# A change to a kernel

A Trainium2 kernel in raw Bass. Each change is traced through the code before it is run; then its result is given, and at the end why.

## The inputs

From the reference program:

~~~python
kernel_name = 'mk_adaln_d1_jaxref_r8_272dc4'
~~~

The reference program's inputs, by name, type and shape:

~~~text
L0_attn_x: float32 [8, 256, 256]
L0_attn_rms1_w: float32 [256]
L0_attn_rms2_w: float32 [256]
L0_attn_Wq: float32 [256, 1536]
L0_attn_Wk: float32 [256, 1536]
L0_attn_Wv: float32 [256, 3072]
L0_attn_Wa: float32 [256, 32]
L0_attn_Wb: float32 [256, 32]
L0_attn_Wg: float32 [256, 3072]
L0_attn_dt_bias: float32 [32]
L0_attn_A_log: float32 [32]
L0_attn_conv_q_w: float32 [1536, 4]
L0_attn_conv_k_w: float32 [1536, 4]
L0_attn_conv_v_w: float32 [3072, 4]
L0_attn_gnorm_w: float32 [96]
L0_attn_Wo: float32 [3072, 256]
L0_attn_W1: float32 [256, 704]
L0_attn_W3: float32 [256, 704]
L0_attn_W2: float32 [704, 256]
L0_ffn_gate_w: float32 [256, 8]
L0_ffn_w1: float32 [8, 256, 128]
L0_ffn_b1: float32 [8, 128]
L0_ffn_w2: float32 [8, 128, 256]
L0_ffn_b2: float32 [8, 256]
L0_ffn_shared_w1: float32 [256, 256]
L0_ffn_shared_b1: float32 [256]
L0_ffn_shared_w2: float32 [256, 256]
L0_ffn_shared_b2: float32 [256]
L0_c: float32 [8, 256]
L0_wmod: float32 [256, 1536]
~~~

## The kernel

This version passes the check below. Parts that the changes do not touch are left out, as marked.

~~~python
from contextlib import ExitStack
import concourse.bass as bass
from concourse import mybir
F32 = mybir.dt.float32
BF16 = mybir.dt.bfloat16
U32 = mybir.dt.uint32
ALU = mybir.AluOpType
ACT = mybir.ActivationFunctionType
AX_X = mybir.AxisListType.X
B, T, D = 8, 256, 256
H, DK, DV = 32, 48, 96
TAPS = 4
INTER = 704
E, HID = 8, 128
SH = 2 * HID
P = 128
KT = D // P
CH = T // P
QH = 4
NQ = H // QH
PAIRS = QH // 2
QV = QH * DV
# ... lines 23 to 29 stand in the diff
GT = 4
GROUPS = TILES // GT
GTOK = GT * P
MT = (INTER + P - 1) // P
# ... lines 34 to 41 stand in the diff
def wait_apart(eng, sem, value, passed):
    if isinstance(value, int):
        wait(eng, sem, value)
    else:
        eng.wait_ge(sem, value)
        eng.sem_inc(passed, 1)
def groups(eng, turn):
    turn(0)
    with eng.Fori(1, GROUPS) as g:
        turn(g)
class Chain:
    def __init__(self, eng, sem, turn=0, per=0):
        self.eng, self.sem, self.base, self.per, self.n = eng, sem, turn * per, per, 0
    def link(self, ins):
        self.n += 1
        ins.then_inc(self.sem, 1)
        self.eng.wait_ge(self.sem, self.base + self.n)
    def add(self, ins):
        self.n += 1
        ins.then_inc(self.sem, 1)
    def sync(self):
        self.eng.wait_ge(self.sem, self.base + self.n)
    def sync_apart(self, passed):
        wait_apart(self.eng, self.sem, self.base + self.n, passed)
    def close(self):
        assert self.n == self.per, (self.n, self.per)
def bc(ap, axis, n):
    v = ap.unsqueeze(axis)
    shape = list(v.shape)
    shape[axis] = n
    return v.broadcast_to(shape)
def prepare(nc, A, mem, scr):
    with ExitStack() as ctx:
        sb = lambda name, shape, dt=F32: ctx.enter_context(nc.sbuf_tensor("p1_" + name, shape, dt))
        sem = lambda name: ctx.enter_context(nc.semaphore("p1_" + name))
        ps = ctx.enter_context(nc.psum_tensor("p1_ps", [P, 8, 512], F32))
        x1 = sb("x1", [P, TILES, D])
        modb = sb("modb", [P, B, 2 * D])
        ct = sb("ct", [P, KT, B])
        cs = sb("cs", [P, KT, B])
        wmod = sb("wmod", [P, KT, 6 * D])
        mod = sb("mod", [B, 6 * D])
        sgn = sb("sgn", [B, 6 * D])
# ... lines 85 to 89 left out
        st = sb("st", [P, GT, 6])
# ... lines 91 to 107 left out
        acts, done, late, passed, passed_pool = (sem(n) for n in ("acts", "done", "late", "passed", "passed_pool"))
# ... lines 109 to 111 left out
        def _(sp):
            sp.dma_start(mem["const"][:], A["consts"]).then_inc(ld, 16)
# ... lines 114 to 125 left out
            sp.dma_start(scr["mod"], mod[:]).then_inc(mod_st, 16)
            sp.wait_ge(mod_st, 16)
            sp.dma_start(modb[:], scr["mod"][:, 0:2 * D].partition_broadcast(P)).then_inc(modb_ld, 16)
# ... lines 129 to 139 left out
        def _(pe):
# ... lines 141 to 147 left out
            def turn(g):
                pe.wait_ge(hn_ok, (g + 1) * GT)
                wait(pe, ht_ok, g * KT)
                for k in range(KT):
                    for j in range(GT):
                        last = pe.transpose(ps[:, 3 + k, j * P:(j + 1) * P], hn[:, j, k * P:(k + 1) * P],
                                            mem["const"][:, C_ID:C_ID + P])
# ... lines 155 to 158 left out
            for w in range(2):
                for g in range(GROUPS):
                    for k in range(KT):
                        last = pe.matmul(ps[H * g:H * (g + 1), w, :], wab[:, k, H * w:H * (w + 1)],
                                         mem["hT"][:, k, g * GTOK:(g + 1) * GTOK], start=(k == 0), stop=(k == KT - 1))
                last.then_inc(z_ps, 1)
            pe.wait_ge(beta_ok, 1)
            for j in range(GT):
                last = pe.transpose(ps[:, 2, j * P:(j + 1) * P], tmp["b"][:, j * P:(j + 1) * P],
                                    mem["const"][:, C_ID:C_ID + P])
            last.then_inc(bt_ps, 1)
        @block.gpsimd
        def _(pool):
            pool.memset(nh[:], -0.5).then_inc(half_ok, 1)
            pool.wait_ge(half_ok, 1)
            def turn(g):
                wait_apart(pool, var_ok, g + 1, passed_pool)
                pool.tensor_tensor(rstd[:], var[:], nh[:], ALU.pow).then_inc(rstd_ok, 1)
                wait_apart(pool, ms_ok, g + 1, passed_pool)
# ... lines 178 to 180 left out
        def _(act):
            act.wait_ge(ld, 16 * NLD)
            act.activation(cs[:], ct[:], ACT.Silu).then_inc(c_silu, 1)
            def turn(g):
                act.wait_ge(h0_ok, (g + 1) * 2)
                for j in range(GT):
                    act.activation(sq[:, j, :], mem["acc"][:, g * GT + j, :], ACT.Square,
                                   accum_out=ss[:, j:j + 1]).then_inc(ss_ok, 1)
                for k in range(KT):
                    act.wait_ge(tr_ps, g * KT + k + 1)
                    act.activation(mem["hT"][:, k, bass.ts(g, GTOK)], ps[:, 3 + k, :], ACT.Copy,
                                   scale=w1c[:, k:k + 1]).then_inc(ht_ok, 1)
# ... lines 193 to 195 left out
            act.activation(tmp["u"][:], tmp["p"][:], ACT.Exp, scale=-1.0).then_inc(u_ok, 1)
            act.wait_ge(z_ps, 2)
            act.activation(tmp["zb"][:], ps[:, 1, :], ACT.Exp, scale=-1.0).then_inc(eb_ok, 1)
            act.wait_ge(sp_ok, 1)
            act.activation(tmp["a"][:], tmp["z"][:], ACT.Exp, scale=-1.0).then_inc(a_ok, 1)
        @block.vector
        def _(v):
            c = Chain(v, dve)
            v.wait_ge(ld, 16 * NLD)
# ... lines 205 to 210 stand in the diff
            for n in (1, 4):
                c.add(v.tensor_scalar(mod[:, n * D:(n + 1) * D], mod[:, n * D:(n + 1) * D], 1.0, None, ALU.add))
            for n in (2, 5):
                c.add(v.tensor_scalar(sgn[:, n * D:(n + 1) * D], mod[:, n * D:(n + 1) * D], 0.0, 2.0, ALU.is_ge, ALU.mult))
            c.sync()
            for n in (2, 5):
                ns = slice(n * D, (n + 1) * D)
                c.link(v.tensor_scalar(sgn[:, ns], sgn[:, ns], -1.0, None, ALU.add))
                c.link(v.tensor_tensor(mod[:, ns], mod[:, ns], sgn[:, ns], ALU.mult))
                v.scalar_tensor_tensor(mod[:, ns], mod[:, ns], 0.25, sgn[:, ns], ALU.max, ALU.mult).then_inc(mod_ok, 1)
            v.wait_ge(modb_ld, 16)
            v.wait_ge(ldx, 16 * GROUPS)
            def turn(g):
                c = Chain(v, done, g, 3 * GT + 2)
                acc = mem["acc"]
# ... lines 226 to 233 left out
                for j in range(GT):
                    c.add(v.tensor_scalar(acc[:, g * GT + j, :], x1[:, g * GT + j, :], mv[:, j, 0:1], rstd[:, j:j + 1],
                                          ALU.subtract, ALU.mult))
                c.sync()
                for half, op in ((1, ALU.mult), (0, ALU.add)):
                    for b2 in range(2):
                        v2 = acc[:, bass.ds(g * GT + 2 * b2, 2), :]
                        ins = v.tensor_tensor(v2, v2, bc(modb[:, g * 2 + b2, half * D:(half + 1) * D], 1, 2), op)
                        if half:
                            c.add(ins)
                        else:
                            ins.then_inc(h0_ok, 1)
                    c.sync()
                v.wait_ge(ss_ok, (g + 1) * GT)
                v.tensor_scalar(ms[:], ss[:], 1.0 / D, RMS_EPS, ALU.mult, ALU.add).then_inc(ms_ok, 1)
                v.wait_ge(rr_ok, g + 1)
                wait(v, tr_ps, g * KT)
                for j in range(GT):
                    v.tensor_scalar(hn[:, j, :], acc[:, g * GT + j, :], rr[:, j:j + 1], None, ALU.mult).then_inc(hn_ok, 1)
# ... lines 253 to 258 left out
            v.scalar_tensor_tensor(t["p"][:], t["z"][:], -1.0, t["z"][:], ALU.mult, ALU.max).then_inc(absz_ok, 1)
# ... lines 260 to 263 left out
            c.link(v.tensor_tensor(t["zz"][:], t["u"][:], t["q"][:], ALU.mult))
            c.link(v.tensor_tensor(t["z2"][:], t["zz"][:], t["zz"][:], ALU.mult))
            c.link(v.tensor_scalar(t["p"][:], t["z2"][:], ATANH[-1], None, ALU.mult))
            for k in range(len(ATANH) - 2, 0, -1):
                c.link(v.scalar_tensor_tensor(t["p"][:], t["p"][:], ATANH[k], t["z2"][:], ALU.add, ALU.mult))
            c.link(v.scalar_tensor_tensor(t["p"][:], t["p"][:], 1.0, t["zz"][:], ALU.add, ALU.mult))
            c.link(v.scalar_tensor_tensor(t["p"][:], t["p"][:], 2.0, t["m"][:], ALU.mult, ALU.add))
            v.wait_ge(acts, 1)
            v.tensor_scalar(t["z"][:], t["p"][:], ea[:, 0:1], None, ALU.mult).then_inc(sp_ok, 1)
# ... lines 273 to 276 left out
            for n in range(2 * CH):
                v.tensor_tensor_scan(t["bc"][:, n * P:(n + 1) * P], t["a"][:, n * P:(n + 1) * P],
                                     t["zero"][:, n * P:(n + 1) * P], 1.0, ALU.mult, ALU.add).then_inc(bcum_ok, 1)
            v.wait_ge(bt_ps, 1)
            for j in range(GT):
                out = mem["beta"][:].rearrange("p (q g a) (c h) -> p a c g q h", q=NQ, g=GROUPS, c=CH)[:, j // 2, j % 2]
# ... lines 283 to 285 left out
def delta_rule(nc, A, mem, scr):
    with ExitStack() as ctx:
        sb = lambda name, shape, dt=F32: ctx.enter_context(nc.sbuf_tensor("dr_" + name, shape, dt))
        sem = lambda name: ctx.enter_context(nc.semaphore("dr_" + name))
        ps = ctx.enter_context(nc.psum_tensor("dr_ps", [P, 8, 512], F32))
        A0, A1, X0, X1, X2, CW, CX, CO = range(8)
        hb = sb("hb", [P, NB, KT, T])
        abc = sb("abc", [P, NB, QH, T])
        bcb = sb("bcb", [P, NB, PAIRS, P])
# ... lines 295 to 299 left out
        gw = sb("gw", [P, VT])
        y = sb("y", [P, 4, T])
        qk = sb("qk", [P, PAIRS, CH, 2, P])
        vT = sb("vT", [P, VT, T])
        sq = sb("sq", [P, 2, PAIRS, T])
        dec = sb("dec", [P, U, P])
        am = sb("am", [P, NB, U, 2, P])
        b16 = sb("b16", [P, NB, U, P], BF16)
# ... lines 308 to 313 stand in the diff
        kg = sb("kg", [P, NB, QH, 64])
        kqb = sb("kqb", [P, NB, PAIRS, 2, P])
        gs = sb("gs", [P, NB, CH, QV])
        w = sb("w", [P, CH, QV])
        r16 = sb("r16", [P, QV], BF16)
        S = sb("S", [P, PAIRS, 2 * DV])
        og = sb("og", [P, CH, QV])
        oT = sb("oT", [P, VT, P])
        sqo = sb("sqo", [P, QV])
        kk = sb("kk", [P, U])
        rkk = sb("rkk", [P, U])
        gam = sb("gam", [P, NB, U])
        nrm = sb("nrm", [P, NB, U])
        e2 = sb("e2", [P, NB, U])
        cj = sb("cj", [P, QH])
        mso = sb("mso", [P, QH])
        vo = sb("vo", [P, QH])
        fo = sb("fo", [P, QH])
        half = sb("half", [P, U])
        nhalf = sb("nhalf", [P, QH])
# ... lines 334 to 344 stand in the diff
        def steps(eng, turn):
            turn((0, 0), None, None, None)
            turn((1, 1), (0, 0), None, None)
            turn((2, 2), (1, 1), (0, 0), None)
            full = STEPS - 3
            loops = full // NB
            with eng.Fori(0, loops) as i:
                for m in range(NB):
                    d = i * NB + m
                    turn((d + 3, m), (d + 2, (m + 2) % NB), (d + 1, (m + 1) % NB), (d, m))
            for d in range(loops * NB, full):
                turn((d + 3, d % NB), (d + 2, (d + 2) % NB), (d + 1, (d + 1) % NB), (d, d % NB))
            d = full
            turn(None, (d + 2, (d + 2) % NB), (d + 1, (d + 1) % NB), (d, d % NB))
            turn(None, None, (d + 2, (d + 2) % NB), (d + 1, (d + 1) % NB))
            turn(None, None, None, (d + 2, (d + 2) % NB))
        C_AT = {0: [("w0", 0)], 1: [("residual", 0, 0)], 2: [("delta", 0, 0)], 3: [("residual", 0, 1)],
                4: [("delta", 0, 1)], 5: [("state_out",)], 6: [("ks",), ("mean", 0)], 7: [("w0", 1)],
                8: [("residual", 1, 0), ("gated", 0)], 9: [("delta", 1, 0), ("oT", 0)], 10: [("residual", 1, 1), ("wo", 0)],
                11: [("delta", 1, 1), ("acc", 0)], 12: [("out", 1)], 13: [("mean", 1)]}
        D_AT = {0: [("gated", 1)], 1: [("oT", 1)], 3: [("wo", 1)], 4: [("acc", 1)]}
        A_AT = {0: [("qk", 0)], 1: [("taps", 0, 0)], 2: [("taps", 0, 1), ("qk", 1), ("decays", 0)],
                3: [("taps", 1, 0)], 4: [("taps", 1, 1), ("v", 0)], 5: [("taps", 2, 0)],
                6: [("taps", 2, 1), ("norms",), ("v", 1)], 7: [("gains",), ("taps", 3, 0), ("gate", 0)],
                8: [("keys",), ("gate", 1)], 9: [("scores", 0)], 10: [("decayed", 0, 0), ("decayed", 0, 1)],
                11: [("scores", 1), ("decays", 1)], 12: [("decayed", 1, 0), ("values", 0)],
# ... lines 371 to 383 stand in the diff
            steps(eng, lambda a, b, c, d: slots(a, b, c, d, on))
# ... lines 385 to 391 stand in the diff
            sp.dma_start(wo[:], A["Wo"].rearrange("(t p) n -> p t n", p=P)).then_inc(s["c_ld"], 16)
            sp.dma_start(gw[:], A["gnorm_w"]).then_inc(s["c_ld"], 16)
            sp.wait_ge(s["set_ok"], 6)
            def weights(q):
                wait_apart(sp, s["v_ps"], q * B * 2, s["passed_sp"])
                wait_apart(sp, s["g_ps"], q * B * 2, s["passed_sp"])
                wait_apart(sp, s["v_ok"], q * B * VT, s["passed_sp"])
# ... lines 399 to 403 left out
                for wt, name in ((wv, "Wv"), (wg, "Wg")):
                    sp.dma_start(wt[:], A[name][:, bass.ds(q * QV, QV)].rearrange("(k p) n -> p k n", k=KT)
# ... lines 406 to 412 left out
            def batch(q, b):
                it = q * B + b
                m = it % NB
                if not isinstance(it, int) or it >= NB:
                    wait_apart(sp, s["g_ps"], (it - NB + 1) * 2, s["passed_sp"])
                    wait_apart(sp, s["dec_ok"], (it - NB + 1) * U, s["passed_sp"])
                    wait_apart(sp, s["kqb_ok"], (it - NB + 1) * PAIRS, s["passed_sp"])
                wait_apart(sp, s["h_ld"], it * 16, s["passed_sp"])
                wait_apart(sp, s["a_ld"], it * 16, s["passed_sp"])
                wait_apart(sp, s["b_ld"], it * 32, s["passed_sp"])
                sp.dma_start(hb[:, m], mem["hT"][:, :, bass.ts(b, T)]).then_inc(s["h_ld"], 16)
                sp.dma_start(abc[:, m], scr["a"][b, bass.ds(q * QH, QH), :].partition_broadcast(P)).then_inc(s["a_ld"], 16)
# ... lines 425 to 437 stand in the diff
            on = {n: nothing for n in PIECES}
# ... lines 439 to 461 stand in the diff
                        last = pe.matmul(ps[:, (X2, X1)[g], (u % QH) * P:(u % QH + 1) * P], tt[:, u, :], w16[:, u, :],
# ... lines 463 to 473 stand in the diff
                    last = pe.matmul(ps[:, bank, off:off + T], wt(k), hb[:, m, k, :], start=(k == 0), stop=(k == KT - 1))
                return last
            def qk_(st, n):
                it, m = st
                if n == 0:
                    pe.wait_ge(s["w_ld"], (it // B + 1) * (16 * WDMAS))
                    pe.wait_ge(s["h_ld"], (it + 1) * 16)
# ... lines 481 to 491 left out
            def norms(st):
# ... lines 493 to 495 left out
                for c in range(CH):
                    for n in range(2):
                        for a in range(PAIRS):
                            at = c * 2 * QH + n * QH + 2 * a
                            last = pe.matmul(ps[:, A1, T + at:T + at + 2], sq[:, n, a, c * P:(c + 1) * P],
                                             const[:, C_HEAD:C_HEAD + 2], start=True, stop=True)
                last.then_inc(s["n_ps"], 1)
            def gate(st, c):
# ... lines 504 to 509 left out
            def keys(st):
# ... lines 511 to 513 left out
                for a in range(PAIRS):
                    last = pe.transpose(ps[:, A1, a * P:(a + 1) * P], qk[:, a, 0, 0, :], ident)
                last.then_inc(s["kt_ps"], 1)
            def scores(st, c):
# ... lines 518 to 529 left out
            def values(st, c):
# ... lines 531 to 533 left out
                wait(pe, s["rs_ok"], (it - 1) * 2 * REFINE)
                wait(pe, s["r_ok"], it * CH + c if c else 0)
# ... lines 536 to 543 left out
            def w0(st, c):
                it, m = st
                pe.wait_ge(s["tt_ok"], ((it + 1) * LEVELS - 1) * 2 + c + 1)
                pe.wait_ge(s["r16_ok"], it + 1) if c == 0 else pe.wait_ge(s["r1h_ok"], it + 1)
                heads(CW, lambda h: tf[:, m, c * QH + h, :], rhs16[:, m, c, :], True).then_inc(s["w0_ps"], 1)
            def residual(st, c, r):
                it, m = st
                pe.wait_ge(s["w_ok"], (it * 2 + c) * (REFINE + 1) + r + 1)
                if c == 0 and r == 0:
                    pe.wait_ge(s["r_ok"], (it + 2) * CH if not isinstance(it, int) else min(it + 2, STEPS) * CH)
# ... lines 554 to 593 left out
            def wo_(st, c):
                it, m = st
                pe.wait_ge(s["oT_ok"], (it * CH + c + 1) * VT)
                for t in range(VT):
                    last = pe.matmul(ps[:, CO, 0:D], oT[:, t, :], wo[:, (it // B) * VT + t, :],
                                     start=(t == 0), stop=(t == VT - 1))
                last.then_inc(s["wo_ps"], 1)
            on.update(merge1=merge1, merge2=merge2, qk=qk_, v=v_, norms=norms, gate=gate, keys=keys, scores=scores,
                      values=values, w0=w0, residual=residual, delta=delta, out=outputs, state_out=state_out, ks=ks,
                      oT=turn_out, wo=wo_)
            pe.wait_ge(s["c_ld"], 32)
            run(pe, on)
        @block.vector
        def _(v):
            on = {n: nothing for n in PIECES}
            def merge1(st, l, g):
                it, m = st
                pe_done = (it * LEVELS + l) * 2 + g + 1
# ... lines 612 to 619 stand in the diff
                order = [(x, t) for x in range(1, TAPS) for t in tiles]
                for x, t in (order[3 * part:3 * part + 3]):
                    if x == 1:
                        v.wait_ge(s["tap0"], it * NT + base + len(tiles))
                    else:
                        v.wait_ge(s["tap"], it * NT * 3 + base * 3 + (x - 2) * len(tiles) + t - base + 1)
                    off, slot = (t - base) * T, t % (2 * PAIRS)
                    v.scalar_tensor_tensor(y[:, slot, x:T], ps[:, (A0, A1)[n % 2], off:off + T - x],
                                           cw[:, t, TAPS - 1 - x:TAPS - x], y[:, slot, x:T],
                                           ALU.mult, ALU.add).then_inc(s["tap"], 1)
            def decays(st, c):
                it, m = st
                v.wait_ge(s["a_ld"], (it + 1) * 16)
                for h in range(QH):
                    u = c * QH + h
                    v.tensor_tensor_scan(dec[:, u, :], abc[:, m, h, c * P:(c + 1) * P], ident, 0.0,
                                         ALU.mult, ALU.add).then_inc(s["dec_ok"], 1)
            def gains(st):
# ... lines 638 to 640 left out
                n4 = ps[:, A1, T:T + 2 * U].rearrange("p (c n h) -> p c n h", c=CH, n=2)
                v.tensor_scalar(kk[:].rearrange("p (c h) -> p c h", c=CH), n4[:, :, 0, :], L2_EPS, None,
                                ALU.add).then_inc(s["nk"], 1)
                v.tensor_scalar(e2[:, m].rearrange("p (c h) -> p c h", c=CH), n4[:, :, 1, :], L2_EPS, DK * RMS_EPS,
                                ALU.add, ALU.mult).then_inc(s["rk"], 1)
# ... lines 646 to 648 left out
                v.tensor_tensor(gam[:, m], rkk[:], mem["beta"][:, it, :], ALU.mult).then_inc(s["gam_ok"], 1)
            def keys(st):
                it, m = st
                v.wait_ge(s["gam_ok"], it + 1)
                v.wait_ge(s["dec_ok"], it * U + QH)
                v.tensor_tensor(cj[:], gam[:, m, 0:QH], dec[:, 0:QH, P - 1], ALU.mult).then_inc(s["cj_ok"], 1)
                v.wait_ge(s["cj_ok"], it + 1)
                v.wait_ge(s["kt_ps"], it + 1)
                v.tensor_tensor(kg[:, m], ps[:, A1, 0:QH * 64].rearrange("p (h d) -> p h d", h=QH),
                                bc(cj[:], 2, 64), ALU.mult).then_inc(s["kg_ok"], 1)
            def decayed(st, c, side):
                it, m = st
                v.wait_ge(s["dec_ok"], it * U + QH * (c + 1))
                v.wait_ge(s["kk_ps"], it * CH + c + 1)
                for a in range(PAIRS):
                    u = c * QH + 2 * a + side
                    ins = v.scalar_tensor_tensor(
                        am[:, m, u], ps[:, (A0, A1)[side], a * 2 * P:(a + 1) * 2 * P].rearrange("p (n t) -> p n t", n=2),
                        gam[:, m, u:u + 1], bc(dec[:, u, :], 1, 2), ALU.mult, ALU.mult)
                ins.then_inc(s["am_ok"], 1)
            def values(st, c):
# ... lines 670 to 672 left out
                v.tensor_tensor(rhs[:, m, c].rearrange("p (h d) -> p h d", h=QH),
                                ps[:, CX, 0:QV].rearrange("p (h d) -> p h d", h=QH),
                                bc(nrm[:, m, c * QH:(c + 1) * QH], 2, DV), ALU.mult).then_inc(s["r_ok"], 1)
# ... lines 676 to 691 left out
            def mean(st, c):
# ... lines 693 to 697 left out
                v.scalar_tensor_tensor(vo[:], mso[:], 1.0 / DV, e2[:, m, c * QH:(c + 1) * QH], ALU.mult,
                                       ALU.add).then_inc(s["vo_ok"], 1)
            def gated(st, c):
                it, m = st
                v.wait_ge(s["fo_ok"], it * CH + c + 1)
                for h in range(QH):
                    hs = slice(h * DV, (h + 1) * DV)
                    v.scalar_tensor_tensor(og[:, c, hs], ps[:, CO, hs], fo[:, h:h + 1], gs[:, m, c, hs], ALU.mult,
                                           ALU.mult).then_inc(s["og_ok"], 1)
            def acc(st, c):
                it, m = st
# ... lines 709 to 715 stand in the diff
            v.memset(S[:], 0.0).then_inc(s["set_ok"], 1)
            v.memset(mso[:], 0.0).then_inc(s["acc_ok"], 1)
            v.wait_ge(s["set_ok"], 6)
            run(v, on)
        @block.scalar
        def _(act):
            on = {n: nothing for n in PIECES}
# ... lines 723 to 730 stand in the diff
                act.copy(dst, ps[:, (X0, X2)[g], :].rearrange("p (u n) -> p u n", u=QH)).then_inc(s["tt_ok"], 1)
            def qk_(st, n):
                it, m = st
                act.wait_ge(s["qk_ps"], it * 2 + n + 1)
                wait(act, s["v_ok"], it * VT)
                for a in range(PAIRS):
                    act.activation(y[:, 2 * n + a, :], ps[:, (A0, A1)[n], a * T:(a + 1) * T], ACT.Copy,
                                   scale=cw[:, 2 * n + a, TAPS - 1:TAPS]).then_inc(s["tap0"], 1)
            def qk_silu(st, n):
                it, m = st
                wait(act, s["kk_ps"], it * CH)
                wait(act, s["kqb_ok"], it * PAIRS)
                for a in range(PAIRS):
                    act.wait_ge(s["tap"], it * NT * 3 + n * PAIRS * 3 + 2 * PAIRS + a + 1)
                    act.activation(qk[:, a, :, 1 - n, :], y[:, 2 * n + a, :].rearrange("p (c t) -> p c t", c=CH),
                                   ACT.Silu).then_inc(s["qk_ok"], 1)
                act.wait_ge(s["qk_ok"], it * 2 * PAIRS + (n + 1) * PAIRS)
                wait(act, s["n_ps"], it)
                act.activation(sq[:, 1 - n, 1, :].rearrange("p (c t) -> p c t", c=CH), qk[:, 1, :, 1 - n, :],
                               ACT.Square).then_inc(s["sq_ok"], 1)
            def v_(st, n):
# ... lines 752 to 754 left out
                for j, t in enumerate((range(2), range(2, VT))[n]):
                    act.activation(y[:, t, :], ps[:, (A0, A1)[n], j * T:(j + 1) * T], ACT.Copy,
                                   scale=cw[:, 2 * PAIRS + t, TAPS - 1:TAPS]).then_inc(s["tap0"], 1)
            def v_silu(st, n):
                it, m = st
                wait(act, s["vt_ps"], it * CH)
# ... lines 761 to 764 left out
            def gate(st, c):
                it, m = st
                act.wait_ge(s["g_ps"], it * CH + c + 1)
                wait(act, s["og_ok"], (it - NB + 1) * CH * QH)
                act.activation(gs[:, m, c, :], ps[:, A0, 0:QV], ACT.Silu).then_inc(s["gs_ok"], 1)
            def negate(st, c):
                it, m = st
                act.wait_ge(s["am_ok"], it * 4 + 2 * c + 2)
                act.activation(b16[:, m, c * QH:(c + 1) * QH, :], am[:, m, c * QH:(c + 1) * QH, 0, :], ACT.Copy,
                               scale=-1.0).then_inc(s["b16_c"], 1)
# ... lines 775 to 789 left out
            def squares(st, c):
# ... lines 791 to 797 left out
            def turn_out(st, c):
                it, m = st
                act.wait_ge(s["ot_ps"], it * CH + c + 1)
                for t in range(VT):
                    act.activation(oT[:, t, :], ps[:, CO, t * P:(t + 1) * P], ACT.Copy,
                                   scale=gw[:, t:t + 1]).then_inc(s["oT_ok"], 1)
            on.update(merge2=merge2, qk=qk_, qk_silu=qk_silu, v=v_, v_silu=v_silu, gate=gate, negate=negate, round=round_,
                      w0=w0, delta=delta, state_out=lambda st: squares(st, 0), out=squares, ks=ks, oT=turn_out)
            act.wait_ge(s["c_ld"], 32)
            run(act, on)
        @block.gpsimd
        def _(pool):
            on = {n: nothing for n in PIECES}
            def squares(st, n):
                it, m = st
                wait_apart(pool, s["n_ps"], it, s["passed_pool"])
                wait_apart(pool, s["qk_ok"], it * 2 * PAIRS + n * PAIRS + 1, s["passed_pool"])
                pool.tensor_tensor(sq[:, 1 - n, 0, :].rearrange("p (c t) -> p c t", c=CH), qk[:, 0, :, 1 - n, :],
                                   qk[:, 0, :, 1 - n, :], ALU.mult).then_inc(s["sq_ok"], 1)
            def gains(st):
                it, m = st
                wait_apart(pool, s["nk"], it + 1, s["passed_pool"])
                pool.tensor_tensor(nrm[:, m], kk[:], half[:], ALU.pow).then_inc(s["nrm_ok"], 1)
                wait_apart(pool, s["qk_ok"], (it + 1) * 2 * PAIRS, s["passed_pool"])
                wait_apart(pool, s["b_ld"], (it + 1) * 32, s["passed_pool"])
                for a in range(PAIRS):
                    pool.tensor_tensor(kqb[:, m, a], qk[:, a, 1], bc(bcb[:, m, a, :], 1, 2), ALU.mult).then_inc(s["kqb_ok"], 1)
            def select(st, c):
                it, m = st
                us = slice(c * QH, (c + 1) * QH)
                wait_apart(pool, s["b16_c"], it * CH + c + 1, s["passed_pool"])
                pool.affine_select(b16[:, m, us, :], b16[:, m, us, :], [[0, QH], [-1, P]], ALU.not_equal, 1.0, base=0,
                                   channel_multiplier=1).then_inc(s["b16_ok"], 1)
                pool.affine_select(am[:, m, us, 0, :], am[:, m, us, 0, :], [[0, QH], [-1, P]], ALU.not_equal, 1.0, base=0,
                                   channel_multiplier=1).then_inc(s["ia_ok"], 1)
            def scale(st, c):
# ... lines 834 to 840 stand in the diff
            pool.wait_ge(s["set_ok"], 6)
            run(pool, on)
def experts(nc, A, mem, scr):
    with ExitStack() as ctx:
        sb = lambda name, shape, dt=F32: ctx.enter_context(nc.sbuf_tensor("ex_" + name, shape, dt))
        sem = lambda name: ctx.enter_context(nc.semaphore("ex_" + name))
        ps = ctx.enter_context(nc.psum_tensor("ex_ps", [P, 8, 512], F32))
        W1 = sb("W1", [P, KT, INTER])
# ... lines 849 to 851 left out
        gate_w = sb("gate_w", [P, KT, E])
        ew1 = sb("ew1", [P, KT, E, HID])
        eb1 = sb("eb1", [P, E])
        ew2 = sb("ew2", [P, E, D])
        b2 = sb("b2", [E + 1, D])
# ... lines 857 to 865 left out
        st = sb("st", [P, GT, 6])
# ... lines 867 to 870 left out
        lg = sb("lg", [P, GT, E])
        top = sb("top", [P, GT, E])
        idx = sb("idx", [P, GT, E], U32)
# ... lines 874 to 877 left out
        g2 = sb("g2", [P, GT, E])
        gates = sb("gates", [P, GT, 16])
        gT9 = sb("gT9", [E + 1, GTOK])
# ... lines 881 to 883 left out
        names = """ld x_ld mod_ld out_st set_ok ss_ok ms_ok rr_ok hn_ok tr_ps fT_ok h1_ps s1_ok gT_ok o2_ps x2_ok
            var_ok rstd_ok lg_ps dl_ok ed_ok gates_ok gt_ps gt9_ok sh_ps shT_ok he_ps he_ok y0_ps y0_ok e_ps e_ok out_ok
            chain passed passed_pool passed_sp""".split()
        s = {n: sem(n) for n in names}
        const = mem["const"]
        ident = const[:, C_ID:C_ID + P]
        acc = mem["acc"]
# ... lines 891 to 894 left out
        def _(sp):
# ... lines 896 to 913 left out
            def turn(g):
                wait_apart(sp, s["out_ok"], g, s["passed_sp"])
                sp.dma_start(modb[:], scr["mod"][bass.ds(g * 2, 2), 2 * D:6 * D].rearrange("b (n d) -> b n d", n=4)
                             .partition_broadcast(P)).then_inc(s["mod_ld"], 16)
                sp.dma_start(xg[:], x_v[:, bass.ts(g, GT), :]).then_inc(s["x_ld"], 16)
                wait_apart(sp, s["out_ok"], g + 1, s["passed_sp"])
# ... lines 920 to 923 left out
        def _(pe):
            pe.wait_ge(s["ld"], 16 * LDS)
            def turn(g):
# ... lines 927 to 933 left out
                wait(pe, s["e_ok"], g * E * GT)
                transposes(0)
                for m in range(MT):
# ... lines 937 to 939 left out
                    else:
                        wait(pe, s["he_ok"], g * E)
# ... lines 942 to 947 left out
                wait(pe, s["y0_ok"], g)
# ... lines 949 to 970 left out
                def hidden(e):
                    if e < 2:
                        pe.wait_ge(s["shT_ok"], g * SLOTS + e + 1)
                    else:
                        pe.wait_ge(s["he_ok"], g * E + e - 1)
# ... lines 976 to 989 left out
                for e in range(E):
                    if e + 1 < E:
                        hidden(e + 1)
                    pe.wait_ge(s["he_ok"], g * E + e + 1)
                    if e >= 2:
                        pe.wait_ge(s["e_ok"], (g * E + e - 1) * GT)
# ... lines 996 to 1001 left out
        def _(pool):
            pool.memset(nh[:], -0.5).then_inc(s["set_ok"], 1)
            pool.wait_ge(s["set_ok"], 1)
            def turn(g):
                wait_apart(pool, s["ms_ok"], g + 1, s["passed_pool"])
                pool.tensor_tensor(rr[:], ms[:], nh[:], ALU.pow).then_inc(s["rr_ok"], 1)
                for n in range(2):
                    wait_apart(pool, s["var_ok"], g * 2 + n + 1, s["passed_pool"])
# ... lines 1010 to 1013 left out
        def _(act):
            act.wait_ge(s["ld"], 16 * LDS)
            def turn(g):
                wait(act, s["ms_ok"], g)
                for j in range(GT):
                    act.activation(sq[:, j, :], acc[:, g * GT + j, :], ACT.Square, accum_out=ss[:, j:j + 1]).then_inc(s["ss_ok"], 1)
                for k in range(KT):
                    act.wait_ge(s["tr_ps"], g * 2 * KT + k + 1)
                    act.activation(fT[:, k, :], ps[:, k, :], ACT.Copy, scale=w2c[:, k:k + 1]).then_inc(s["fT_ok"], 1)
# ... lines 1023 to 1037 left out
                act.copy(gT9[:], ps[0:E + 1, 3, :]).then_inc(s["gt9_ok"], 1)
                for e in range(E):
                    act.wait_ge(s["he_ps"], g * E + e + 1)
                    if e >= 2:
                        act.wait_ge(s["e_ps"], g * E + e - 1)
# ... lines 1043 to 1045 left out
        def _(v):
            v.memset(gates[:], 1.0)
            def turn(g):
                c = Chain(v, s["chain"], g, CHAIN_EX)
                v.wait_ge(s["ss_ok"], (g + 1) * GT)
                v.tensor_scalar(ms[:], ss[:], 1.0 / D, RMS_EPS, ALU.mult, ALU.add).then_inc(s["ms_ok"], 1)
                v.wait_ge(s["rr_ok"], g + 1)
                for j in range(GT):
                    v.tensor_scalar(hn[:, j, :], acc[:, g * GT + j, :], rr[:, j:j + 1], None, ALU.mult).then_inc(s["hn_ok"], 1)
                for m in range(MT):
# ... lines 1056 to 1058 left out
                    v.tensor_tensor(gT[0:M, m, :], s1[0:M, m % 2, :], ps[0:M, 3 + 2 * (m % 2), :], ALU.mult).then_inc(s["gT_ok"], 1)
                for n in range(2):
# ... lines 1061 to 1079 left out
                    for j in js:
                        c.add(v.tensor_scalar(hn[:, j, :], x2[:, j, :], mv[:, j, 0:1], rstd[:, j:j + 1], ALU.subtract,
                                              ALU.mult))
                    c.sync()
                    v2 = hn[:, 2 * n:2 * n + 2, :]
                    c.link(v.tensor_tensor(v2, v2, bc(modb[:, n, 2, :], 1, 2), ALU.mult))
                    v.tensor_tensor(v2, v2, bc(modb[:, n, 1, :], 1, 2), ALU.add).then_inc(s["hn_ok"], 2)
                v.wait_ge(s["lg_ps"], g + 1)
                c.add(v.tensor_copy(lg[:], ps[:, 2, 0:GT * E].rearrange("p (j e) -> p j e", j=GT)))
# ... lines 1089 to 1100 left out
                c.link(v.tensor_tensor(pr[:, :, 1], pr[:, :, 0], ed[:], ALU.mult))
                for j in range(GT):
                    for n, dst in ((0, gates[:, j, 0:E]), (1, g2[:, j, :])):
                        c.add(v.tensor_scalar(dst, const[:, C_IOTA:C_IOTA + E], idf[:, j, n:n + 1], pr[:, j, n:n + 1],
                                              ALU.is_equal, ALU.mult))
                c.sync()
                v.tensor_tensor(gates[:, :, 0:E], gates[:, :, 0:E], g2[:], ALU.add).then_inc(s["gates_ok"], 1)
                v.wait_ge(s["y0_ps"], g + 1)
                wait(v, s["out_st"], g * 16)
                v.tensor_copy(yo[:].rearrange("p (n j) d -> p n (j d)", n=2), ps[:, 6:8, :]).then_inc(s["y0_ok"], 1)
                v.wait_ge(s["y0_ok"], g + 1)
                for e in range(E):
                    v.wait_ge(s["e_ps"], g * E + e + 1)
                    if e:
                        v.wait_ge(s["e_ok"], (g * E + e) * GT)
                    for j in range(GT):
                        v.scalar_tensor_tensor(yo[:, j, :], ps[:, 2 * (e % 2) + j // 2, (j % 2) * D:(j % 2 + 1) * D],
                                               gates[:, j, e:e + 1], yo[:, j, :], ALU.mult, ALU.add).then_inc(s["e_ok"], 1)
                v.wait_ge(s["e_ok"], (g + 1) * E * GT)
                for n in range(2):
                    v2 = yo[:, 2 * n:2 * n + 2, :]
                    c.add(v.tensor_tensor(v2, v2, bc(modb[:, n, 3, :], 1, 2), ALU.mult))
                c.sync()
                v.tensor_tensor(yo[:], yo[:], x2[:], ALU.add).then_inc(s["out_ok"], 1)
                c.close()
            groups(v, turn)
CHAIN_EX = 41
def adaln_block(nc, A):
    with ExitStack() as ctx:
        sb = lambda name, shape, dt=F32: ctx.enter_context(nc.sbuf_tensor(name, shape, dt))
# ... lines 1131 to 1136 stand in the diff
            "beta": sb("beta", [P, STEPS, U]),
        }
        scr = {
# ... lines 1140 to 1145 stand in the diff
        experts(nc, A, mem, scr)
def constants():
    import numpy as np
    c = np.zeros((P, C_COLS), np.float32)
# ... lines 1150 to 1162 stand in the diff
_FFN = ["gate_w", "w1", "b1", "w2", "b2", "shared_w1", "shared_b1", "shared_w2", "shared_b2"]
def kernel(**inputs):
    import numpy as np
    import concourse.bacc as bacc
    from concourse.bass_utils import run_bass_kernel_spmd
    nc = bacc.Bacc("TRN2", target_bir_lowering=False, num_devices=1)
    named = {n: "L0_attn_" + n for n in _ATTN} | {n: "L0_ffn_" + n for n in _FFN} | {"c": "L0_c", "wmod": "L0_wmod"}
    host = {n: np.asarray(inputs[full]) for n, full in named.items()}
    host["c"] = host["c"].T.reshape(KT, P, B).transpose(1, 0, 2)
# ... lines 1172 to 1174 left out
    host["gnorm_w"] = np.concatenate([host["gnorm_w"]] * QH).reshape(VT, P).T
    host = {n: np.ascontiguousarray(a) for n, a in host.items()}
    host["consts"] = constants()
    A = {n: nc.dram_tensor("in_" + n, a.shape, mybir.dt.from_np(a.dtype), kind="ExternalInput").ap()
         for n, a in host.items()}
    A["out"] = nc.dram_tensor("out", (B, T, D), F32, kind="ExternalOutput").ap()
# ... lines 1181 to 1183 left out
~~~

## The check

Each version is built for the chip and then run in the instruction-level simulator with its race detector on. The run must end, and the outputs must be finite and agree with the reference within bounds. A version can fail by a data race, a semaphore race, a deadlock, NaN or inf, wrong values, a read of memory that it has not written, or a refusal by the build. The simulator fills memory that was never written with NaN and refuses most reads of bytes that still belong to an earlier tile.

## Change 1, to the kernel above

~~~diff
--- before.py
+++ after.py
@@ -23,7 +23,11 @@
 VT = QV // P
 STEPS = NQ * B
 U = CH * QH
-LEVELS = 7
+BASE = 16
+NB16 = P // BASE
+LEVELS = 3
+LVL0 = 4
+SPLIT = (0, 5, 10, BASE - 1)
 REFINE = 2
 NB = 3
 TILES = B * T // P
@@ -34,8 +38,12 @@
 RMS_EPS = 1e-5
 L2_EPS = 1e-6
 ATANH = [1.0 / (2 * k + 1) for k in range(9)]
-C_ID, C_MASK, C_HEAD, C_IOTA = 0, P, P * (1 + LEVELS), P * (1 + LEVELS) + 2
-C_COLS = C_IOTA + E
+C_ID, C_MASK, C_HEAD = 0, P, P * (1 + LEVELS)
+C_IOTA = C_HEAD + 2
+C_BD = C_IOTA + E
+C_HALF = C_BD + P
+C_E16 = C_HALF + 2 * BASE
+C_COLS = C_E16 + BASE
 def wait(eng, sem, value):
     if not (isinstance(value, int) and value <= 0):
         eng.wait_ge(sem, value)
@@ -205,6 +213,7 @@
             const = mem["const"]
             v.memset(tmp["zero"][:], 0.0)
             v.tensor_copy(mem["id16"][:], const[:, C_ID:C_ID + P])
+            v.tensor_copy(mem["bd32"][:], const[:, C_BD:C_BD + P])
             v.tensor_copy(mem["mask"][:], const[:, C_MASK:C_MASK + LEVELS * P].rearrange("p (l n) -> p l n", l=LEVELS))
             v.wait_ge(mod_ps, 1)
             c.link(v.tensor_copy(mod[:], ps[0:B, 0:3, :].rearrange("b n m -> b (n m)")))
@@ -308,6 +317,11 @@
         tn = sb("tn", [P, U, P], BF16)
         tt = sb("tt", [P, U, P], BF16)
         w16 = sb("w16", [P, U, P], BF16)
+        ab = sb("ab", [P, BASE, U, BASE], BF16)
+        xb = sb("xb", [P, U, BASE])
+        xt = sb("xt", [P, U, BASE])
+        c32 = sb("c32", [P, U, 2 * BASE], BF16)
+        c32t = sb("c32t", [P, U, 2 * BASE], BF16)
         tf = sb("tf", [P, NB, U, P], BF16)
         rhs = sb("rhs", [P, NB, CH, QV])
         rhs16 = sb("rhs16", [P, NB, CH, QV], BF16)
@@ -334,11 +348,12 @@
         names = """w_ld h_ld a_ld b_ld c_ld set_ok qk_ps v_ps g_ps n_ps kt_ps kk_ps vt_ps
             tap0 tap qk_ok v_ok sq_ok nk rk gam_ok e2_ok nrm_ok cj_ok kg_ok gs_ok dec_ok am_ok b16_c b16_ok ia_ok
             kqb_ok r_ok r16_ok p1 p2 p3 mask_ok tn_ok tt_ok
+            d_st ab_ld xs xb_ok c32_ok c32t_ok te_ok
             w0_ps res_ps d_ps s_ps ks_ps o_ps ot_ps wo_ps w_ok rs_ok S_ok r1_ok r1h_ok sqo_ok mso_ok vo_ok fo_ok
             og_ok oT_ok acc_ok passed_pool passed_sp""".split()
         s = {n: sem(n) for n in names}
         WDMAS = KT * 2 + 2 + 2 * QH + 1
-        const, id16, mask = mem["const"], mem["id16"], mem["mask"]
+        const, id16, mask, bd32 = mem["const"], mem["id16"], mem["mask"], mem["bd32"]
         ident = const[:, C_ID:C_ID + P]
         NT = 2 * PAIRS + VT
         block = ctx.enter_context(nc.Block())
@@ -371,13 +386,17 @@
                 13: [("decayed", 1, 1), ("round", 0)], 14: [("values", 1)]}
         A_FIRST = {3: [("qk_silu", 0)], 5: [("qk_silu", 1)], 7: [("v_silu", 0)], 8: [("v_silu", 1)],
                    11: [("negate", 0)], 14: [("negate", 1)]}
+        B_AT = {5: [("base", 0)], 6: [("base", 1)], 7: [("base", 2), ("expand",)]}
+        HALVES = 15
+        M_FIRST = 8
         def slots(a, b, c, d, on):
-            for half in range(2 * LEVELS + 1):
-                if b and half:
-                    on["merge2"](b, (half - 1) // 2, (half - 1) % 2)
-                if b and half < 2 * LEVELS:
-                    on["merge1"](b, half // 2, half % 2)
-                for st, pieces in ((a, A_FIRST), (c, C_AT), (d, D_AT), (a, A_AT)):
+            for half in range(HALVES):
+                k = half - M_FIRST
+                if b and k > 0:
+                    on["merge2"](b, (k - 1) // 2, (k - 1) % 2)
+                if b and 0 <= k < 2 * LEVELS:
+                    on["merge1"](b, k // 2, k % 2)
+                for st, pieces in ((a, A_FIRST), (c, C_AT), (b, B_AT), (d, D_AT), (a, A_AT)):
                     for piece in pieces.get(half, []) if st else []:
                         on[piece[0]](st, *piece[1:])
         def run(eng, on):
@@ -385,7 +404,7 @@
         def nothing(*_):
             return None
         PIECES = ("merge1", "merge2", "w0", "delta", "residual", "ks", "out", "state_out", "mean", "gated", "oT", "wo",
-                  "acc", "qk", "qk_silu", "v", "v_silu", "taps", "gate", "norms", "gains", "decays", "keys", "scores", "decayed", "negate",
+                  "acc", "base", "expand", "qk", "qk_silu", "v", "v_silu", "taps", "gate", "norms", "gains", "decays", "keys", "scores", "decayed", "negate",
                   "values", "round")
         @block.sync
         def _(sp):
@@ -425,13 +444,33 @@
                 for side in range(2):
                     src = scr["b"][b, bass.ds(q * QH, QH), :].rearrange("(a s) t -> s a t", s=2)[side]
                     sp.dma_start(bcb[64 * side:64 * side + 64, m], src.partition_broadcast(64)).then_inc(s["b_ld"], 16)
+            def blocks(it):
+                m = it % NB
+                wait_apart(sp, s["b16_ok"], (it + 1) * CH, s["passed_sp"])
+                wait_apart(sp, s["ab_ld"], it * (16 * NB16), s["passed_sp"])
+                for n in range(NB16):
+                    rows = slice(n * BASE, (n + 1) * BASE)
+                    sp.dma_start(scr["d"][n], b16[rows, m, :, rows]).then_inc(s["d_st"], 16)
+                wait_apart(sp, s["d_st"], (it + 1) * (16 * NB16), s["passed_sp"])
+                wait_apart(sp, s["xb_ok"], it, s["passed_sp"])
+                for n in range(NB16):
+                    sp.dma_start(ab[n * BASE:(n + 1) * BASE].rearrange("p j u i -> p (j u i)"),
+                                 scr["d"][n].rearrange("j u i -> (j u i)").partition_broadcast(BASE)
+                                 ).then_inc(s["ab_ld"], 16)
             weights(0)
             for b in range(B):
                 batch(0, b)
+                if b >= 2:
+                    blocks(b - 2)
             with sp.Fori(1, NQ) as q:
+                batch(q, 0)
+                blocks(q * B - 2)
                 weights(q)
-                with sp.Fori(0, B) as b:
+                with sp.Fori(1, B) as b:
                     batch(q, b)
+                    blocks(q * B + b - 2)
+            blocks(STEPS - 2)
+            blocks(STEPS - 1)
             sp.wait_ge(s["acc_ok"], STEPS * CH + 1)
         @block.tensor
         def _(pe):
@@ -439,23 +478,22 @@
             def merge1(st, l, g):
                 it, m = st
                 if l == 0:
-                    pe.wait_ge(s["b16_ok"], it * CH + g + 1)
+                    pe.wait_ge(s["te_ok"], (it + 1) * 2)
                     if g == 0:
                         wait(pe, s["tt_ok"], (it * LEVELS - 1) * 2 + 1 if not isinstance(it, int) or it else 0)
                 else:
                     pe.wait_ge(s["tt_ok"], (it * LEVELS + l - 1) * 2 + g + 1)
-                    if l > 1:
-                        pe.wait_ge(s["tn_ok"], (it * (LEVELS - 2) + l - 2) * 2 + g + 1)
+                    pe.wait_ge(s["tn_ok"], (it * (LEVELS - 1) + l - 1) * 2 + g + 1)
                 for u in range(QH * g, QH * g + QH):
                     last = pe.matmul(ps[:, (X0, X1)[g], (u % QH) * P:(u % QH + 1) * P], b16[:, m, u, :],
-                                     id16[:] if l == 0 else tn[:, u, :], start=True, stop=True)
+                                     tn[:, u, :], start=True, stop=True)
                 last.then_inc(s["p1"], 1)
             def merge2(st, l, g):
                 it, m = st
                 pe.wait_ge(s["mask_ok"], (it * LEVELS + l) * 2 + g + 1)
                 if g == 0:
                     wait(pe, s["tt_ok"], (it * LEVELS + l) * 2 if not isinstance(it, int) or it or l else 0)
-                middle = 0 < l < LEVELS - 1
+                middle = l < LEVELS - 1
                 us = range(QH * g, QH * g + QH)
                 if middle:
                     for u in us:
@@ -463,11 +501,10 @@
                                          start=True, stop=True)
                     last.then_inc(s["p2"], 1)
                     if g == 1:
-                        pe.wait_ge(s["tn_ok"], (it * (LEVELS - 2) + l - 1) * 2 + 1)
-                wt = tn if l == 0 else w16
+                        pe.wait_ge(s["tn_ok"], (it * (LEVELS - 1) + l) * 2 + 1)
                 for u in us:
-                    last = pe.matmul(ps[:, (X0, X2)[g], (u % QH) * P:(u % QH + 1) * P], wt[:, u, :],
-                                     id16[:] if l == 0 else tt[:, u, :], start=True, stop=True)
+                    last = pe.matmul(ps[:, (X0, X2)[g], (u % QH) * P:(u % QH + 1) * P], w16[:, u, :],
+                                     tt[:, u, :], start=True, stop=True)
                 last.then_inc(s["p3"], 1)
             def project(bank, off, wt, m):
                 for k in range(KT):
@@ -612,8 +649,24 @@
                 v.wait_ge(s["p1"], pe_done)
                 wait(v, s["p3"], pe_done - 2 if not isinstance(pe_done, int) or pe_done > 2 else 0)
                 us = slice(QH * g, QH * g + QH)
-                v.tensor_tensor((tn if l == 0 else w16)[:, us, :], ps[:, (X0, X1)[g], :].rearrange("p (u n) -> p u n", u=QH),
+                v.tensor_tensor(w16[:, us, :], ps[:, (X0, X1)[g], :].rearrange("p (u n) -> p u n", u=QH),
                                 bc(mask[:, l, :], 1, QH), ALU.mult).then_inc(s["mask_ok"], 1)
+            def expand(st):
+                it, m = st
+                v.wait_ge(s["xb_ok"], it + 1)
+                v.tensor_tensor(c32[:].rearrange("p u (h i) -> p u h i", h=2), bc(xb[:], 2, 2),
+                                bc(const[:, C_HALF:C_HALF + 2 * BASE].rearrange("p (h i) -> p h i", h=2), 1, U),
+                                ALU.mult).then_inc(s["c32_ok"], 1)
+                v.wait_ge(s["c32_ok"], it + 1)
+                v.transpose(c32t[:].rearrange("p u i -> p (u i)"), c32[:].rearrange("p u i -> p (u i)")
+                            ).then_inc(s["c32t_ok"], 1)
+                wait(v, s["p3"], it * LEVELS * 2)
+                blk = bc(bd32[:].rearrange("p (n i) -> p n i", i=2 * BASE), 1, U)
+                v.tensor_tensor(tt[:].rearrange("p u (n i) -> p u n i", i=2 * BASE), bc(c32[:], 2, P // (2 * BASE)), blk,
+                                ALU.mult).then_inc(s["te_ok"], 1)
+                v.wait_ge(s["c32t_ok"], it + 1)
+                v.tensor_tensor(tn[:].rearrange("p u (n i) -> p u n i", i=2 * BASE), bc(c32t[:], 2, P // (2 * BASE)), blk,
+                                ALU.mult).then_inc(s["te_ok"], 1)
             def taps(st, n, part):
                 it, m = st
                 base, tiles = 2 * n, range(2 * n, min(2 * n + 2, NT))
@@ -709,7 +762,7 @@
                 v.wait_ge(s["wo_ps"], it * CH + c + 1)
                 at = mem["acc"][:, (it % B) * CH + c, :]
                 v.tensor_tensor(at, at, ps[:, CO, 0:D], ALU.add).then_inc(s["acc_ok"], 1)
-            on.update(merge1=merge1, taps=taps, decays=decays, gains=gains, keys=keys, decayed=decayed, values=values,
+            on.update(merge1=merge1, expand=expand, taps=taps, decays=decays, gains=gains, keys=keys, decayed=decayed, values=values,
                       residual=residual, state_out=state, ks=ks, mean=mean, gated=gated, acc=acc)
             v.memset(wqk[:], 0.0).then_inc(s["set_ok"], 1)
             v.memset(cw[:], 0.0).then_inc(s["set_ok"], 1)
@@ -723,8 +776,8 @@
             def merge2(st, l, g):
                 it, m = st
                 us = slice(QH * g, QH * g + QH)
-                if 0 < l < LEVELS - 1:
-                    act.wait_ge(s["p2"], (it * (LEVELS - 2) + l - 1) * 2 + g + 1)
+                if l < LEVELS - 1:
+                    act.wait_ge(s["p2"], (it * (LEVELS - 1) + l) * 2 + g + 1)
                     act.copy(tn[:, us, :], ps[:, (X2, X1)[g], :].rearrange("p (u n) -> p u n", u=QH)).then_inc(s["tn_ok"], 1)
                 act.wait_ge(s["p3"], (it * LEVELS + l) * 2 + g + 1)
                 dst = tf[:, m, us, :] if l == LEVELS - 1 else tt[:, us, :]
@@ -834,7 +887,22 @@
                 it, m = st
                 wait_apart(pool, s["vo_ok"], it * CH + c + 1, s["passed_pool"])
                 pool.tensor_tensor(fo[:], vo[:], nhalf[:], ALU.pow).then_inc(s["fo_ok"], 1)
-            on.update(qk_silu=squares, gains=gains, negate=select, mean=scale)
+            def base(st, part):
+                it, m = st
+                n = it * (2 * BASE - 2)
+                if part == 0:
+                    wait_apart(pool, s["ab_ld"], (it + 1) * (16 * NB16), s["passed_pool"])
+                    wait_apart(pool, s["c32_ok"], it, s["passed_pool"])
+                    pool.tensor_copy(xb[:], bc(const[:, C_E16:C_E16 + BASE], 1, U)).then_inc(s["xs"], 1)
+                for j in range(SPLIT[part], SPLIT[part + 1]):
+                    left = BASE - 1 - j
+                    wait_apart(pool, s["xs"], n + 2 * j + 1, s["passed_pool"])
+                    pool.tensor_tensor(xt[:, :, 0:left], bc(xb[:, :, j], 2, left), ab[:, j, :, j + 1:BASE],
+                                       ALU.mult).then_inc(s["xs"], 1)
+                    wait_apart(pool, s["xs"], n + 2 * j + 2, s["passed_pool"])
+                    ins = pool.tensor_tensor(xb[:, :, j + 1:BASE], xb[:, :, j + 1:BASE], xt[:, :, 0:left], ALU.add)
+                    ins.then_inc(s["xb_ok"] if j == BASE - 2 else s["xs"], 1)
+            on.update(qk_silu=squares, base=base, gains=gains, negate=select, mean=scale)
             pool.memset(half[:], 0.5).then_inc(s["set_ok"], 1)
             pool.memset(nhalf[:], -0.5).then_inc(s["set_ok"], 1)
             pool.memset(vo[:], 1.0).then_inc(s["set_ok"], 1)
@@ -1131,6 +1199,7 @@
         mem = {
             "const": sb("const", [P, C_COLS]),
             "id16": sb("id16", [P, P], BF16),
+            "bd32": sb("bd32", [P, P], BF16),
             "mask": sb("mask", [P, LEVELS, P], BF16),
             "acc": sb("acc", [P, TILES, D]),
             "hT": sb("hT", [P, KT, B * T]),
@@ -1140,6 +1209,7 @@
             "mod": nc.dram_tensor("scr_mod", (B, 6 * D), F32, kind="Internal").ap(),
             "a": nc.dram_tensor("scr_a", (B, H, T), F32, kind="Internal").ap(),
             "b": nc.dram_tensor("scr_b", (B, H, P), F32, kind="Internal").ap(),
+            "d": nc.dram_tensor("scr_d", (NB16, BASE, U, BASE), BF16, kind="Internal").ap(),
         }
         prepare(nc, A, mem, scr)
         delta_rule(nc, A, mem, scr)
@@ -1150,13 +1220,17 @@
     i = np.arange(P)
     c[:, C_ID:C_ID + P] = np.eye(P)
     for l in range(LEVELS):
-        size = 1 << l
+        size = 1 << (LVL0 + l)
         same = i[:, None] // (2 * size) == i[None, :] // (2 * size)
         other = i[:, None] // size != i[None, :] // size
         c[:, C_MASK + l * P:C_MASK + (l + 1) * P] = (same & other) | (i[:, None] == i[None, :])
     c[0:64, C_HEAD] = 1.0
     c[64:128, C_HEAD + 1] = 1.0
     c[:, C_IOTA:C_IOTA + E] = np.arange(E)
+    c[:, C_BD:C_BD + P] = i[:, None] // (2 * BASE) == i[None, :] // (2 * BASE)
+    j = np.arange(2 * BASE)
+    c[:, C_HALF:C_HALF + 2 * BASE] = (i[:, None] // BASE) % 2 == j[None, :] // BASE
+    c[:, C_E16:C_E16 + BASE] = i[:, None] % BASE == j[None, :BASE]
     return c
 _ATTN = ["x", "rms1_w", "rms2_w", "Wq", "Wk", "Wv", "Wa", "Wb", "Wg", "dt_bias", "A_log", "conv_q_w", "conv_k_w",
          "conv_v_w", "gnorm_w", "Wo", "W1", "W3", "W2"]
~~~

### Trace

1. The diff in order.
- LEVELS goes from 7 to 3, and BASE=16, NB16=8, LVL0=4, SPLIT=(0,5,10,15) are new.
- Constant columns are rearranged, with C_BD, C_HALF and C_E16 added.
- `bd32` is copied in prepare.
- New buffers are ab, xb, xt, c32, c32t. New semaphores are d_st, ab_ld, xs, xb_ok, c32_ok, c32t_ok, te_ok.
- Slots: merges move to halves 8–14; B_AT places base at 5, 6, 7 and expand at 7.
- sp gains `blocks`, and the batch/weights order changes.
- PE merges lose the l==0 special cases. V gains expand, ACT's tn copy now covers l=0, Pool gains base.
- mem gains bd32, scr gains d, and masks start at size 16.

2. Is the algebra right? `b16[s,t]` is -A[t,s] for s<t, with 1 on the diagonal from `select`. Block n stores d[n][j,u,i], and ab broadcasts it over its 16 partitions. Base starts at xb[p,i]=(p%16==i), then for each j adds xb[j]*ab[j,i] for i>j. This solves (I+A)x=e_p, so xb[p,i]=T[i,p], the transposed inverse, which is the role of `tt`. c32 places it in the proper half of a 32-block. Per the Trainium skill's VectorE page, the DVE transpose works on independent 32×32 blocks, so c32t is T, the role of `tn`. bd32 zeroes the other 32-blocks. Merging then needs sizes 16, 32, 64, and `1 << (LVL0 + l)` gives them. The update T·mask((I-A)T) is the old one. Values are right.

3. Shapes. bc(xb,2,2) is [P,8,2,16], as is the C_HALF view. bc(c32,2,4) is [P,8,4,32], as is blk. At j=14, left=1 and ab[:,14,:,15:16] is [P,8,1]. C_COLS is 512+2+8+128+32+16=698, and constants() fills every new range. Pool touches only SBUF. The expand operands are all in SBUF.

4. xs count. One copy, 15 products and 14 sums give 30, equal to `2 * BASE - 2`. For j=0 the waits are n+1 and n+2; for j=7, n+15 and n+16; for j=14, n+29 and n+30. The last sum goes to xb_ok. Each Pool instruction waits for its producer, so none of the Q7 core hazard arises. The next step's copy waits `c32_ok` ≥ it, after V has read xb and after xb_ok.

5. DMA ordering in `blocks`. The store waits b16_ok (it+1)*2 and ab_ld it*128, so d is no longer being read. The load waits d_st (it+1)*128, the full sum of all eight stores, and xb_ok it, so ab is free. Pool waits ab_ld (it+1)*128; the next loads need xb_ok it+1, so no later increment can meet that wait. Full counts are what the Trainium skill's DMA page asks for. Totals are 8192 at step 63.

6. Can sp block itself? Startup issues batch 0, 1, 2, then blocks(0), up to blocks(5) after batch 7. At q=1 it issues batch 8, blocks(6), weights(1), batch 9, blocks(7). Turn 7 needs blocks(6), already issued before weights(1) waits for step 7's v_ps at 16. Turn 8 needs blocks(7), behind weights(1) and batch 9; batch 9 waits g_ps 14, step 6. These come from turn 7 or earlier. In the middle, q=4: batch 32, blocks(30), weights, batch 33, blocks(31), the same pattern. The tail issues blocks(62), blocks(63). No cycle there.

7. Do the slots cross? Half 5 Pool runs squares before base, and half 7 base before gains. V's expand at 7 needs xb_ok, and PE's first merge1 at 8 needs te_ok. Half 9 runs merge2(0,0) and merge1(0,1); half 13 merge2(2,0), merge1(2,1); half 14 only merge2(2,1). Every wait points backward or to an earlier piece of the same slot.

8. Bank reuse with the new p2 at l=0. g=0 writes X2 and p3 writes X0; merge2 waits tt_ok it*6 first, so ACT has emptied X2. g=1 writes p2 to X1 after mask_ok for X1, then waits tn_ok (it*2+l)*2+1 before p3 writes X2. tn_ok counts four per step: at it=1, l=0, g=0 ACT waits p2≥5, matching. merge1 at l=1 waits tn_ok it*4+g+1, also matching.

9. tt, tn and w16 reuse. Expand waits p3 ≥ it*6, every matmul of the previous step. PE had earlier waited on ACT's tt and tn writes. w16 waits p3 at pe_done-2, its last reader. Removing PE's b16_ok wait leaves b16_ok → sp → ab_ld → Pool → xb_ok → V → te_ok → PE. Negate three steps later waits am_ok, which V issues after waiting for the old xb_ok, hence after the store's read.

10. Did halves 0–7 lean on removed merge waits? Previously V's p1 wait at half 7 also placed `gains`, reading A1, behind PE's `v` piece writing A1 at half 6. The gains waits (lines 638 to 640) and PE's waits in v, norms and gate are left out, so this cannot be shown unordered. Printed pieces (gate on og_ok, residual on r_ok, qk on v_ok) name their own hazards. A residual risk remains.

11. Space. ab 4096, xb 512, xt 512, c32 512, c32t 512 give 6144; bd32 adds 256; mask drops 1024 and const 1344, net 4032. mem totals 38888. Printed delta_rule buffers total about 127.4 KB before the additions, and the omitted weights by their uses about 34.9 KB. The sum is roughly 208,000 bytes against about 212,800. This appears to fit, though the omitted shapes are inferred. Semaphores number 69 of the 256 on the core, of which some are reserved.

12. Forecast: no printed line yields a fault. The riskiest new access is the DMA read of b16 with its trip through scr d, closed by the b16_ok, d_st, ab_ld and xb_ok waits. The remaining doubt is ordering of A0/A1 in the early halves, held by unseen lines. A pass is expected.

Verdict before the run: it passes the check (chance of passing: 72 in 100).

### Result

The version passed the check. It also gave the right result on a Trainium2 chip.

## Why change 1 passed

A near version deadlocked:

~~~text
DeadlockException: Deadlock detected!
simulate(): machine quiescent with 33 timeline(s) still parked — deadlock:
  core 0 I-1426: parked on SemWait { wait: SyncWait { sync_type: semaphore, id: 179, ant_name: Some("dr_te_ok"), wait_mode: sem_ge_imm, wait_value: Some(4), wait_reg: None }, receive_overhead_ns: 12 }
  core 0 I-3557: parked on SemWait { wait: SyncWait { sync_type: semaphore, id: 176, ant_name: Some("dr_xb_ok"), wait_mode: sem_ge_imm, wait_value: Some(2), wait_reg: None }, receive_overhead_ns: 7 }
[cut]
~~~

From that version to this one:

~~~diff
--- before.py
+++ after.py
@@ -890,5 +890,5 @@
             def base(st, part):
                 it, m = st
-                n = it * (2 * BASE - 1)
+                n = it * (2 * BASE - 2)
                 if part == 0:
                     wait_apart(pool, s["ab_ld"], (it + 1) * (16 * NB16), s["passed_pool"])
~~~

The easiest place to break is the count of `xs` in Pool's `base`. One step makes one increment from the `tensor_copy`, 15 from the products and 14 from the sums. The sum at `j == BASE - 2` goes to `xb_ok` instead. That is 30, and `n = it * (2 * BASE - 2)` gives 30, so each `n + 2 * j + 1` and `n + 2 * j + 2` names exactly the increment just made.

The near version used `2 * BASE - 1`, which is 31. Step 0 still works, since n is 0. In step 1 the copy brings `xs` to 31, while j=0 waits for 32. Pool itself is the only engine that raises `xs`, so by the code it parks for good. The message fits. The wait on `dr_xb_ok` for 2 is `expand` at it=1, and the wait on `dr_te_ok` for 4 is PE's `(it + 1) * 2` at it=1. Pool's own wait is likely in the cut part.

The rule comes from the code: a cumulative base must equal the increments that one step makes on that semaphore. Other new reads stand behind `b16_ok`, `d_st`, `ab_ld`, `xb_ok`, `c32_ok`, `c32t_ok` and `te_ok`, with full DMA counts, as the Trainium skill's DMA page requires.

The trace in hindsight. The forecast was right. Step 4 decided it: it counted 30 against `2 * BASE - 2` and tried j=0, 7 and 14. The near run breaks that very count. Steps 5 to 9 recount correctly, including 128 DMA increments per step, 6 `p3` per step and 4 `tn_ok` per step.

Step 11 is false in one figure: "about 127.4 KB" for the printed delta_rule buffers recounts to 128,220 bytes. Its "roughly 208,000 bytes" still follows with the guessed 34.9 KB of unprinted weights; the accepted build settles that the space suffices.

Step 10 rested on left-out lines about `A0` and `A1`. The simulator pass shows no race reported there, and the chip run gave right values, though it does not itself prove the order of those accesses.

To carry over. When a loop body waits on a semaphore with a per-step base, count the increments one step really makes, leaving out any sent to another semaphore, and test the first wait of step 1, because step 0 hides a wrong base.
